# A change to a kernel

A Trainium2 kernel in Tile. Each change is traced through the code before it is run; then its result is given, and at the end why.

## The inputs

From the reference program:

~~~python
kernel_name = 'mk_metaformer_d4_conv_nhwc128_51fdf8'
~~~

The reference program's inputs, by name, type and shape:

~~~text
x: float32 [4, 64, 64, 128]
L0_conv_w_qkv: float32 [128, 384]
L0_conv_b_qkv: float32 [384]
L0_conv_w_dw: float32 [384, 1, 3, 3]
L0_conv_b_dw: float32 [384]
L0_conv_pconv_off_w: float32 [4, 32, 32, 3, 3]
L0_conv_w_off: float32 [4, 18, 128]
L0_conv_b_off: float32 [4, 18]
L0_conv_pconv_mask_w: float32 [32, 32, 3, 3]
L0_conv_w_mask: float32 [9, 128]
L0_conv_b_mask: float32 [9]
L0_conv_w_proj: float32 [128, 128]
L0_conv_b_proj: float32 [128]
L0_ffn_gate_w: float32 [64, 128]
L0_ffn_gate_b: float32 [64]
L0_ffn_weight1: float32 [64, 129, 512]
L0_ffn_weight2: float32 [64, 513, 128]
L1_conv_ln1_gamma: float32 [128]
L1_conv_ln1_beta: float32 [128]
L1_conv_w_gate_a: float32 [128, 128]
L1_conv_w_gate_b: float32 [128, 128]
L1_conv_w_a: float32 [128, 128]
L1_conv_w_b: float32 [128, 128]
L1_conv_ln2_gamma: float32 [128]
L1_conv_ln2_beta: float32 [128]
L1_conv_w_out: float32 [128, 128]
L1_conv_w_gate: float32 [128, 128]
L1_ffn_W: float32 [128, 128]
L1_ffn_V: float32 [128, 128]
L1_ffn_gamma: float32 [128]
L1_ffn_beta: float32 [128]
L2_conv_norm1_w: float32 [1]
L2_conv_norm1_b: float32 [1]
L2_conv_Kcw: float32 [1, 32, 32, 17, 2]
L2_conv_Ksw: float32 [32, 1]
L2_conv_Qcw: float32 [1, 32, 32, 17, 2]
L2_conv_Qsw: float32 [32, 1]
L2_conv_Vcw: float32 [1, 32, 32, 17, 2]
L2_conv_Vsw: float32 [32, 1]
L2_conv_Pcw: float32 [32, 1, 64, 33, 2]
L2_conv_Psw: float32 [1, 32]
L2_conv_attn_w: float32 [1]
L2_conv_attn_b: float32 [1]
L2_conv_norm2_w: float32 [1]
L2_conv_norm2_b: float32 [1]
L2_conv_m0cw: float32 [1, 1, 64, 33, 2]
L2_conv_m0sw: float32 [1, 1]
L2_conv_m1cw: float32 [1, 1, 64, 33, 2]
L2_conv_m1sw: float32 [1, 1]
L2_conv_mon_w: float32 [1]
L2_conv_mon_b: float32 [1]
L2_ffn_router_w: float32 [128, 8]
L2_ffn_router_b: float32 [8]
L2_ffn_expert_w: float32 [8, 128, 128]
L2_ffn_expert_b: float32 [8, 128]
L3_conv_W: float32 [128, 128]
L3_conv_b: float32 [128]
L3_conv_ln_g: float32 [32]
L3_conv_ln_b: float32 [32]
L3_conv_Wf: float32 [256, 128]
L3_conv_bf: float32 [128]
L3_conv_ln2_g: float32 [128]
L3_conv_ln2_b: float32 [128]
L3_ffn_router_w: float32 [128, 8]
L3_ffn_router_b: float32 [8]
L3_ffn_expert_w: float32 [8, 128, 128]
L3_ffn_expert_b: float32 [8, 128]
~~~

## The kernel

This version passes the check below. Parts that the changes do not touch are left out, as marked.

~~~python
import math
from contextlib import ExitStack
import numpy as np
import concourse.bass as bass
import concourse.tile as tile
from concourse import mybir
from concourse.masks import make_identity
F32 = mybir.dt.float32
I32 = mybir.dt.int32
AF = mybir.ActivationFunctionType
ALU = mybir.AluOpType
AX = mybir.AxisListType
PSUM = bass.MemoryType.PSUM
DRAM = bass.MemoryType.DRAM
# ... lines 15 to 77 left out
def deformable_general(k, x, y, w_qkv, b_qkv, w_dw, b_dw, pconv, w_offT, b_off, grid, w_proj, b_proj):
# ... lines 79 to 81 left out
    with ExitStack() as ctx:
        wp = ctx.enter_context(tc.tile_pool(name="df_w", bufs=1))
        big = ctx.enter_context(tc.tile_pool(name="df_b", bufs=1))
        sm = ctx.enter_context(tc.tile_pool(name="df_s", bufs=2))
        gat = ctx.enter_context(tc.tile_pool(name="df_g", bufs=2))
        ps = ctx.enter_context(tc.tile_pool(name="df_ps", bufs=2, space=PSUM))
        dr = ctx.enter_context(tc.tile_pool(name="df_d", bufs=1, space=DRAM))
# ... lines 89 to 310 left out
def window(ap, off, dims):
    return bass.AP(ap.tensor, ap.offset + off, [list(ap.ap[0])] + dims)
def stage_deformable(k, x, y, w_qkv, b_qkv, w_dw, b_dw, pconv, w_offT, b_off, grid, masks, w_proj, b_proj):
    nc, tc = k.nc, k.tc
    with ExitStack() as octx:
        dr = octx.enter_context(tc.tile_pool(name="da_d", bufs=1, space=DRAM))
        fp = octx.enter_context(tc.tile_pool(name="da_f", bufs=1))
# ... lines 318 to 326 left out
def deformable_project(k, fp, x, qd, kd, vd, od, w_qkv, b_qkv, w_dw, b_dw, pconv, w_offT, b_off):
    nc, tc = k.nc, k.tc
    HP = 66
    with ExitStack() as ctx:
        wp = ctx.enter_context(tc.tile_pool(name="dp_w", bufs=1))
        big = ctx.enter_context(tc.tile_pool(name="dp_b", bufs=1))
        sm = ctx.enter_context(tc.tile_pool(name="dp_s", bufs=2))
        ps = ctx.enter_context(tc.tile_pool(name="dp_ps", bufs=2, space=PSUM))
# ... lines 335 to 375 left out
        with tc.tile_pool(name="dp_z", bufs=1) as zp:
# ... lines 377 to 420 left out
        def depthwise(j, half):
            acc = [ps.tile([128, 8, 64], F32, tag=f"dw{g}", name=f"dw{g}", bufs=1) for g in range(4)]
# ... lines 423 to 433 left out
            for g in range(4):
                src = acc[g].rearrange("p y x -> p (y x)")
# ... lines 436 to 513 left out
        ei = fp.tile([1, 1], I32, tag="ei", name="ei")
        nc.vector.tensor_copy(ei, ef[:, 1:2])
        return nc.values_load(ei[0:1, 0:1], min_val=0, max_val=1)
def deformable_near(k, dr, x, y, qd, kd, vd, od, masks, w_proj, b_proj):
# ... lines 518 to 520 left out
    WB = [5, 9, 15, 21]
    CW = [w + 7 for w in W]
    PP = [12 * (15 + w) for w in W]
    with ExitStack() as ctx:
        wp = ctx.enter_context(tc.tile_pool(name="dn_w", bufs=1))
        sm = ctx.enter_context(tc.tile_pool(name="dn_s", bufs=2))
        ps = ctx.enter_context(tc.tile_pool(name="dn_ps", bufs=1, space=PSUM))
# ... lines 528 to 545 left out
        for i in range(2):
            As.append([wp.tile([128, 4, WB[g], 4, 3], F32, tag=f"A{i}{g}", name=f"A{i}{g}") for g in range(4)])
# ... lines 548 to 563 left out
        last, now, after = [None], [0], [None]
# ... lines 565 to 625 left out
        def product(T):
            accs[T] = [ps.tile([128, 12, CW[g]], F32, tag=f"S{g}", name=f"S{g}") for g in range(4)]
            i, qm, acc = T % 32, qms[T % 2], accs[T]
# ... lines 629 to 642 left out
        def copy_products(T):
            c, t = divmod(T, 4)
            acc = accs.pop(T)
            for g in range(4):
                after[0] = nc.scalar.copy(bands[c][g][:, :, t], acc[g].rearrange("p (a s) c -> p a s c", a=3))
        def attention(c):
# ... lines 649 to 668 left out
            wide = m.unsqueeze(2).to_broadcast([128, 4, 3, 4])
# ... lines 670 to 674 left out
        def spread(c):
            H = Hs.pop(c)
            lg, m, me, taps, wide, each = logits.pop(c)
            nc.scalar.activation(lg, lg, AF.Exp, scale=32 ** (-0.5))
            nc.vector.tensor_reduce(m, taps, axis=AX.XY, op=ALU.add)
            nc.vector.reciprocal(me, wide)
            nc.vector.tensor_tensor(lg, lg, each, op=ALU.mult)
            A = As[c % 2]
            for g in range(1, 4):
                for ty in range(3):
                    nc.vector.tensor_tensor(
                        window(A[g], ty, [[12 * DIL[g], 12], [3, 4], [12, 3]]), window(H, 432 * g + 144 * ty, [[12, 12], [3, 4], [1, 3]]),
                        window(lg, 36 * g + 12 * ty, [[1, 12], [0, 4], [0, 3]]), op=ALU.mult,
                    )
            for tx in range(3):
                nc.vector.tensor_tensor(
                    window(shared, 13 * tx, [[60, 12], [3, 4], [12, 3]]), window(H, 12 * tx, [[36, 12], [3, 4], [1, 3]]),
                    window(lg, tx, [[3, 12], [0, 4], [0, 3]]), op=ALU.mult,
                )
            nc.vector.tensor_reduce(
                window(A[0], 0, [[1, 3], [60, 4], [3, 20]]), window(shared, 0, [[240, 3], [60, 4], [3, 20], [1, 3]]), axis=AX.X, op=ALU.add
            )
# ... lines 697 to 856 left out
def stage_expert_choice(k, gate_wT, gate_b, weight1, bias1, weight2, bias2):
    nc, tc = k.nc, k.tc
    with ExitStack() as ctx:
        wp = ctx.enter_context(tc.tile_pool(name="ec_w", bufs=1))
        wst = ctx.enter_context(tc.tile_pool(name="ec_wst", bufs=3))
        big = ctx.enter_context(tc.tile_pool(name="ec_b", bufs=1))
        sm = ctx.enter_context(tc.tile_pool(name="ec_s", bufs=2))
        ps = ctx.enter_context(tc.tile_pool(name="ec_ps", bufs=2, space=PSUM))
# ... lines 865 to 882 left out
        def load(g):
            w1 = wst.tile([128, 4, 512], F32, tag="w1", name="w1")
            nc.sync.dma_start(w1, weight1[4 * g : 4 * g + 4, 0:128, :].rearrange("e d h -> d e h"))
            w2 = wst.tile([128, 4, 4, 128], F32, tag="w2", name="w2")
# ... lines 887 to 891 left out
        for pr in range(2):
# ... lines 893 to 925 left out
            mw.append(m)
# ... lines 927 to 949 left out
            for i in range(2):
                p = sm.tile([128, 64], F32, tag="p", name="p")
                nc.scalar.copy(p, pp[i])
# ... lines 953 to 955 left out
        for g in range(16):
            w1, w2 = weights.pop(g)
            ph = ps.tile([128, 512], F32, tag="psT", name="ph")
            for j in range(4):
                nc.tensor.matmul(ph[32 * j : 32 * j + 32, :], pooledT[:, 4 * g + j, :], w1[:, j, :], start=True, stop=True)
            hr = sm.tile([128, 512], F32, tag="xT", name="hr", bufs=3)
            nc.scalar.copy(hr, ph)
# ... lines 963 to 972 left out
            for c in range(4):
                for j in range(4):
                    nc.tensor.matmul(po[32 * j : 32 * j + 32, :], h[:, c, j, :], w2[:, j, c, :], start=(c == 0), stop=(c == 3))
# ... lines 976 to 982 left out
        for pr in range(2):
            o = outs[pr]
            nc.vector.tensor_tensor(o, o, b2, op=ALU.add)
            for g in range(8):
                for i in range(2):
                    b = 2 * pr + i
                    pr_ = slice(64 * i, 64 * i + 64)
# ... lines 990 to 996 left out
def prep_ffn0(w):
    w1, w2 = w["L0_ffn_weight1"], w["L0_ffn_weight2"]
    return {
        "e0_gate_wT": w["L0_ffn_gate_w"].T,
        "e0_gate_b": w["L0_ffn_gate_b"],
        "e0_weight1": w1,
        "e0_bias1": w1[:, 128, :].reshape(64, 128, 4).transpose(1, 0, 2),
        "e0_weight2": w2,
        "e0_bias2": w2[:, 512, :],
    }
def stage_triangle(k, ln1_gamma, ln1_beta, w_cat, ln2_gamma, ln2_beta, w_out, w_gate):
    nc, tc = k.nc, k.tc
    with ExitStack() as ctx:
        wp = ctx.enter_context(tc.tile_pool(name="tr_w", bufs=1))
        big = ctx.enter_context(tc.tile_pool(name="tr_b", bufs=1))
        sm = ctx.enter_context(tc.tile_pool(name="tr_s", bufs=3))
        ps = ctx.enter_context(tc.tile_pool(name="tr_ps", bufs=2, space=PSUM))
# ... lines 1014 to 1020 left out
        for i, v in enumerate((ln1_gamma, ln1_beta, ln2_gamma, ln2_beta)):
            nc.scalar.dma_start(vec[:, i : i + 1], v.unsqueeze(1))
        for pr in range(2):
# ... lines 1024 to 1043 left out
            for hf in range(2):
                ab = big.tile([128, 2, 64, 64], F32, tag="ab", name="ab")
                for i2 in range(32):
                    pa = ps.tile([128, 2, 256], F32, tag="psA", name="pa")
                    for ii in range(2):
                        i = 2 * i2 + ii
                        for im in range(2):
                            nc.tensor.matmul(
                                pa[64 * im : 64 * im + 64, ii, :], zT[:, im, 64 * i : 64 * i + 64], wc[:, hf, :],
# ... lines 1053 to 1059 left out
                for c8 in range(8):
                    for im in range(2):
                        rows = slice(64 * im, 64 * im + 64)
                        pu = ps.tile([128, 8, 64], F32, tag=("psU", "psV")[im], name=f"pu{im}")
# ... lines 1064 to 1069 left out
                        if im == 0:
                            nc.scalar.copy(dst, pu[rows])
                        else:
                            nc.vector.tensor_copy(dst, pu[rows])
            gate = lambda im, g: zT[:, im, 512 * g : 512 * g + 512].rearrange("p (t c) -> p t c", t=4)
            for im in range(2):
                for g in range(8):
                    pg = ps.tile([128, 4, 128], F32, tag="psA", name="pg")
                    for j in range(4):
                        t = 4 * g + j
                        nc.tensor.matmul(pg[:, j, :], zT[:, im, 128 * t : 128 * t + 128], wg, start=True, stop=True)
                    nc.scalar.activation(gate(im, g), pg, AF.Sigmoid)
# ... lines 1082 to 1090 left out
            for g in range(16):
                pt = ps.tile([128, 4, 128], F32, tag="psT", name="ptu")
                for jj in range(4):
                    j = 4 * g + jj
                    nc.vector.tensor_scalar(
                        u[:, j, :], u[:, j, :], mv[:, j, 0:1], rs[:, j : j + 1], op0=ALU.subtract, op1=ALU.mult
# ... lines 1097 to 1102 left out
            for im in range(2):
                b = 2 * pr + im
                for g in range(8):
                    po = ps.tile([128, 4, 128], F32, tag="psU", name="po")
                    for j in range(4):
                        t = 4 * g + j
                        nc.tensor.matmul(
                            po[:, j, :], uT[:, im, 2 * t : 2 * t + 2, :].rearrange("p i j -> p (i j)"), wo,
                            start=True, stop=True,
                        )
                    s = gate(im, g)
# ... lines 1114 to 1124 left out
def stage_recurrent(k, wT, w, vT, gamma, beta):
    nc, tc = k.nc, k.tc
    L, NCH, WARM = 32, 128, 16
    with ExitStack() as ctx:
        wp = ctx.enter_context(tc.tile_pool(name="rc_w", bufs=1))
        big = ctx.enter_context(tc.tile_pool(name="rc_b", bufs=1))
        sm = ctx.enter_context(tc.tile_pool(name="rc_s", bufs=2))
        ps = ctx.enter_context(tc.tile_pool(name="rc_ps", bufs=2, space=PSUM))
# ... lines 1133 to 1144 left out
        for b in range(4):
            mv, rstd = k.ln_stats(sm, b, k.eps5)
            for g in range(8):
# ... lines 1148 to 1152 left out
                nc.scalar.copy(xT[:, :, b, 16 * g : 16 * g + 16], pt.rearrange("p (c l) -> p l c", l=L))
# ... lines 1154 to 1164 left out
        nc.vector.tensor_tensor(bias, gb[:, 1:2], bias, op=ALU.subtract)
# ... lines 1166 to 1172 left out
        def step(l, s, prev, dst=None):
            if dst is None:
                dst = sm.tile([128, 2, NCH], F32, tag=f"y{s}", name="y", bufs=3)
            acc = ps.tile([128, 2, NCH], F32, tag=f"acc{s}", name="acc")
            nc.tensor.matmul(acc, wsT, xT[:, l, 2 * s : 2 * s + 2, :], start=True, stop=prev is None)
            if prev is not None:
                nc.tensor.matmul(acc, vt, prev, start=False, stop=True)
            nc.scalar.activation(dst, acc, AF.Sigmoid, bias=bias)
# ... lines 1181 to 1194 left out
        for s in range(2):
            b2 = slice(2 * s, 2 * s + 2)
            d = sm.tile([128, 2, NCH - 1], F32, tag=f"y{s}", name="d", bufs=3)
            nc.vector.tensor_tensor(d, ys[:, b2, 0 : NCH - 1, L - 1], begin[:, b2, 1:NCH], op=ALU.subtract)
# ... lines 1199 to 1224 left out
def stage_fourier(k, a):
    nc, tc = k.nc, k.tc
    with ExitStack() as octx:
        wp = octx.enter_context(tc.tile_pool(name="fo_w", bufs=1))
        dr = octx.enter_context(tc.tile_pool(name="fo_d", bufs=1, space=DRAM))
        def load(pool, name, shape, src=None, eng=None):
            t = pool.tile(shape, F32, tag=name, name=name)
            (eng or nc.sync).dma_start(t, a[name] if src is None else src)
            return t
        dy = load(wp, "dy", [128, 256])
        fw = load(wp, "fw", [128, 8, 66])
        dxi = load(wp, "dxi", [66, 256])
        dyi = load(wp, "dyi", [128, 2, 128])
        blk = load(wp, "blk64", [128, 128])
        par = {}
        for n in ("norm1_w", "norm1_b", "attn_w", "attn_b", "norm2_w", "norm2_b", "mon_w", "mon_b", "m0sw", "m1sw"):
            par[n] = wp.tile([128, 1], F32, tag=n, name=n)
            nc.scalar.dma_start(par[n], a[n].partition_broadcast(128))
        actx = octx.enter_context(ExitStack())
        attp = actx.enter_context(tc.tile_pool(name="fo_at", bufs=1))
        att = attp.tile([128, 2, 32, 64], F32, tag="att", name="att")
        dup = attp.tile([128, 64], F32, tag="dup", name="dup")
        pvw = attp.tile([128, 2, 32], F32, tag="pvw", name="pvw")
        mvs = [wp.tile([128, 32], F32, tag=f"mean{b}", name=f"mean{b}") for b in range(4)]
        rss = [wp.tile([128, 32], F32, tag=f"rstd{b}", name=f"rstd{b}") for b in range(4)]
# ... lines 1250 to 1256 stand in the diff
                v = natural(d, b, g)[n]
                if out:
                    eng.dma_start(v, t[64 * n : 64 * n + 64])
                else:
                    eng.dma_start(t[64 * n : 64 * n + 64], v)
        with ExitStack() as ctx:
            fp = ctx.enter_context(tc.tile_pool(name="fo_x", bufs=1))
# ... lines 1264 to 1269 left out
            with ExitStack() as ctx2:
                tp = ctx2.enter_context(tc.tile_pool(name="fo_t", bufs=1))
                rp = ctx2.enter_context(tc.tile_pool(name="fo_r", bufs=1))
                sm = ctx2.enter_context(tc.tile_pool(name="fo_s", bufs=2))
                ps = ctx2.enter_context(tc.tile_pool(name="fo_ps", bufs=2, space=PSUM))
                full = [128, 17, 32]
                work = lambda i, name, shape=(17, 32): tp.tile([128, *shape], F32, tag=f"t{i}", name=name)
                sgn = load(tp, "sgn", [128, 17])
                msk = load(tp, "msk", [128, 4, 17])
                v, ev, sw = {}, {}, {}
                for n in "qk":
                    sw[n] = tp.tile([128, 32], F32, tag=n + "sw", name=n + "sw")
# ... lines 1282 to 1286 left out
                sw["v"] = tp.tile([128, 2], F32, tag="vsw", name="vsw")
                for r in range(4):
                    for i, n in enumerate(("psw", "vsw")):
                        nc.scalar.dma_start(sw["v"][32 * r : 32 * r + 32, i : i + 1], a[n].unsqueeze(1))
                for i, n in enumerate(("psw", "vsw")):
# ... lines 1292 to 1294 left out
                tt = lambda o, l, r, op: nc.vector.tensor_tensor(o, l, r, op=op)
                def score_factors():
                    sb = sgn.unsqueeze(2).to_broadcast(full)
                    for n in "qk":
                        for part in "ri":
                            w0, w1 = v[n + part], v[n + part + "m"]
                            if part == "i":
                                tt(w1, w1, sb, ALU.mult)
                            tt(w0, w0, w1, ALU.add)
                            nc.vector.tensor_scalar(w0, w0, 0.5, None, op0=ALU.mult)
                            if part == "r":
                                tt(w0, w0, sw[n].unsqueeze(1).to_broadcast(full), ALU.add)
                    t = v["qrm"]
                    for i, (d, l, r) in enumerate(((al, "qr", "kr"), (al, "qi", "ki"), (be, "qr", "ki"), (be, "qi", "kr"))):
                        o = d if i % 2 == 0 else t
                        tt(o, v[l], v[r], ALU.mult)
                        tt(o, o, msk[:, i].unsqueeze(2).to_broadcast(full), ALU.mult)
                        if i % 2 == 1:
                            tt(d, d, t, ALU.add)
                def value_loads():
                    for i, n in enumerate(("vr", "vrm", "vi", "vim", "pr", "pi", "sgv")):
                        ev[n] = work(i, "e" + n, (528,))
                        nc.sync.dma_start(ev[n], bass.AP(a[n].tensor, a[n].offset, [[528, 4], [2112, 32], [1, 528]]))
                def value_factors():
                    tt(ev["vr"], ev["vr"], ev["vrm"], ALU.add)
                    nc.vector.tensor_scalar(ev["vr"], ev["vr"], 0.5, None, op0=ALU.mult)
                    tt(ev["vim"], ev["vim"], ev["sgv"], ALU.mult)
                    tt(ev["vi"], ev["vi"], ev["vim"], ALU.add)
# ... lines 1323 to 1329 stand in the diff
                        tt(t2, ev["pi"], r, ALU.mult)
                        tt(t, t, t2, sign)
# ... lines 1332 to 1339 stand in the diff
                    nc.vector.tensor_copy(mvs[b], mv[:, :, 0])
                    nc.vector.tensor_copy(rss[b], r)
                    s = sm.tile([128, 32], F32, tag="s", name="s")
                    nc.vector.tensor_tensor(s, r, r, op=ALU.mult)
                    nc.vector.tensor_tensor(s, s, mv[:, :, 1], op=ALU.mult)
                    pv = ps.tile([128, 32], F32, tag="pv", name="pv")
# ... lines 1346 to 1354 left out
                    for g in range(8):
# ... lines 1356 to 1361 left out
                        for hf in range(2):
# ... lines 1363 to 1366 left out
                            nc.scalar.copy(
                                rt[:, i0 : i0 + 4].rearrange("p n c y -> p (n c y)"), pr.rearrange("p j c -> p (j c)")
                            )
                    for q in range(2):
                        for w, dst in ((4, xsp), (6, xsw)):
                            px = ps.tile([128, 8, 64], F32, tag="px", name="px")
                            for c in range(2):
                                for e in range(2):
                                    nc.tensor.matmul(
                                        px[64 * e : 64 * e + 64], fw[:, w + c, 0:64],
# ... lines 1377 to 1379 left out
                            if w == 4:
                                nc.scalar.copy(o, px)
                            else:
                                nc.vector.tensor_copy(o, px)
                    ny = sm.tile([128, 3, 32], F32, tag="ny", name="ny")
                    nc.gpsimd.memset(ny, 0.0)
                    for q in range(8):
                        px = ps.tile([128, 4, 2, 33], F32, tag="pt", name="pxt")
                        for j in range(4):
                            for c in range(2):
                                for e in range(2):
                                    mark = nc.tensor.matmul(
                                        px[64 * e : 64 * e + 64, j].rearrange("p c m -> p (c m)"), rt[:, :, c, 32 * e + 4 * q + j], fw[:, c, :],
                                        start=(c == 0), stop=(c == 1),
# ... lines 1394 to 1400 stand in the diff
                            m0 = 132 * (8 * e + q)
                            nc.scalar.dma_start(
                                xtd[b, :, :, m0 : m0 + 132], xt[64 * e : 64 * e + 64].rearrange("p c y m -> p c (y m)")
                            )
                    nc.vector.tensor_copy(ny[:, 2], ny[:, 0])
# ... lines 1406 to 1413 left out
            with tc.tile_pool(name="fo_psh", bufs=1, space=PSUM) as ps:
                ph_ = ps.tile([64, 256], F32, tag="ph", name="ph")
                nc.tensor.matmul(ph_, herm, col, start=True, stop=True)
                nc.vector.tensor_copy(xsp[0:64, 16], ph_)
            with ExitStack() as ctx2:
                yp = ctx2.enter_context(tc.tile_pool(name="fo_y", bufs=3))
                ps = ctx2.enter_context(tc.tile_pool(name="fo_pss", bufs=2, space=PSUM))
                for hg in range(4):
                    hs = slice(8 * hg, 8 * hg + 8)
                    acc = [ps.tile([128, 8, 64], F32, tag=f"acc{bp}", name=f"acc{bp}") for bp in range(2)]
                    for g in range(17):
# ... lines 1425 to 1436 left out
                        for i in range(2):
                            for b in range(4):
                                nc.tensor.matmul(
                                    acc[b // 2][64 * (b % 2) : 64 * (b % 2) + 64], xsp[0:n, g, 64 * b : 64 * b + 64],
                                    ys[i][0:n, :, 64 * b : 64 * b + 64], start=(g == 0 and i == 0), stop=(g == 16 and i == 1),
                                )
                    for bp in range(2):
                        o = att[:, bp, hs, :]
                        m = yp.tile([128, 8, 1], F32, tag="m", name="m")
                        nc.vector.tensor_reduce(m, acc[bp], axis=AX.X, op=ALU.max)
                        nc.vector.tensor_tensor(o, acc[bp], m.to_broadcast([128, 8, 64]), op=ALU.subtract)
                        nc.scalar.activation(o, o, AF.Exp)
                        nc.vector.tensor_reduce(m, o, axis=AX.X, op=ALU.add)
                        nc.vector.reciprocal(m, m)
                        nc.vector.tensor_tensor(o, o, m.to_broadcast([128, 8, 64]), op=ALU.mult)
        php = octx.enter_context(tc.tile_pool(name="fo_ph", bufs=1))
        ph = php.tile([128, 2, 64, 66], F32, tag="ph", name="ph")
# ... lines 1454 to 1465 stand in the diff
                wps = sm.tile([128, 16, 64], F32, tag="wps", name="wps", bufs=1)
                for i in range(2):
                    r = slice(64 * i, 64 * i + 64)
                    nc.vector.tensor_tensor(
                        wps[r], dup[r].unsqueeze(1).to_broadcast([64, 16, 64]),
                        pvw[r, 0, :].rearrange("p (h i) -> p h i", i=2)[:, :, i : i + 1].to_broadcast([64, 16, 64]), op=ALU.mult,
                    )
                for bp in range(2):
                    for q in range(4):
                        pt = ps.tile([128, 4, 128], F32, tag="pt", name="pt")
                        for j in range(4):
                            hp = 4 * q + j
                            nc.tensor.transpose(
                                pt[:, j, :], att[:, bp, 2 * hp : 2 * hp + 2, :].rearrange("p h s -> p (h s)"), k.ident
                            )
                        nc.scalar.copy(attT[:, bp, 4 * q : 4 * q + 4, :], pt)
                for bp in range(2):
                    pt = ps.tile([128, 128], F32, tag="pt", name="pta")
                    for hp in range(16):
                        for i in range(2):
                            r = slice(64 * i, 64 * i + 64)
                            nc.tensor.matmul(pt[r, r], wps[:, hp, :], attT[:, bp, hp, r], start=(hp == 0), stop=(hp == 15))
                    a1T = sm.tile([128, 128], F32, tag="a1T", name="a1T")
                    nc.gpsimd.memset(a1T, 0.0)
                    for i in range(2):
                        r = slice(64 * i, 64 * i + 64)
                        nc.vector.tensor_copy(a1T[r, r], pt[r, r])
                    pair = lambda d: d[2 * bp : 2 * bp + 2].rearrange("b t f -> (b t) f")
                    for q in range(4):
                        xc = sm.tile([128, 2048], F32, tag="xc", name="xc")
                        nc.sync.dma_start(xc, pair(xnd)[:, 2048 * q : 2048 * q + 2048])
                        oc = sm.tile([128, 2048], F32, tag="oc", name="oc")
                        for j in range(4):
                            po = ps.tile([128, 512], F32, tag="po", name="po")
                            nc.tensor.matmul(po, a1T, xc[:, 512 * j : 512 * j + 512], start=True, stop=True)
                            (nc.scalar.copy, nc.vector.tensor_copy)[j % 2](oc[:, 512 * j : 512 * j + 512], po)
                        nc.scalar.dma_start(pair(psd)[:, 2048 * q : 2048 * q + 2048], oc)
# ... lines 1503 to 1554 stand in the diff
            ps = ctx.enter_context(tc.tile_pool(name="fo_psm", bufs=3, space=PSUM))
            mw = []
            s66 = load(bp_, "s66", [66, 1])
            for i in range(2):
                mr = load(bp_, f"m{i}r", [66, 64])
                mi = load(bp_, f"m{i}i", [66, 64])
                nc.vector.tensor_scalar(mi, mi, s66, None, op0=ALU.mult)
                mw.append((mr, mi))
            nbs = []
            for b in range(4):
                nb = bp_.tile([128, 32], F32, tag=f"nb{b}", name=f"nb{b}")
                nc.vector.scalar_tensor_tensor(nb, mvs[b], -1.0, rss[b], op0=ALU.mult, op1=ALU.mult)
                nbs.append(nb)
            tile4 = lambda tag, bufs: sm.tile([128, 4, 128], F32, tag=tag, name=tag, bufs=bufs)
            four = lambda tag: sm.tile([128, 4], F32, tag=tag, name=tag, bufs=8)
            def inverse(left):
                r = sm.tile([128, 2, 4, 128], F32, tag="ir", name="ir", bufs=5)
                for hf in range(2):
# ... lines 1573 to 1575 left out
                    (nc.scalar.copy, nc.vector.tensor_copy)[hf](
# ... lines 1577 to 1583 left out
            def spectral(src, wr, wi):
                r = sm.tile([128, 8, 2, 64], F32, tag="ir", name="fr", bufs=5)
                for hf in range(2):
                    pr = ps.tile([128, 2, 256], F32, tag="pr", name="prf")
                    for j in range(2):
                        nc.tensor.matmul(pr[:, j, :], src[:, 2 * hf + j, :], dy, start=True, stop=True)
                    nc.scalar.copy(
# ... lines 1591 to 1594 left out
                for w, m in ((0, wr), (2, wi)):
# ... lines 1596 to 1600 left out
                    ys.append(y)
# ... lines 1602 to 1605 left out
            def image_stats(src):
                mv = sm.tile([128, 4, 2], F32, tag="mv", name="mv", bufs=8)
                for j in range(4):
                    st = sm.tile([128, 6], F32, tag="st", name="st", bufs=8)
                    nc.vector.bn_stats(st, src[:, j, :])
# ... lines 1611 to 1616 left out
                nc.vector.tensor_tensor(d, mv[:, :, 0], mean, op=ALU.subtract)
# ... lines 1618 to 1633 left out
            def apply(dst, src, scale, bias):
                for j in range(4):
                    nc.scalar.activation(
                        dst[:, j, :], src[:, j, :], AF.Identity, bias=bias[:, j : j + 1], scale=scale[:, j : j + 1]
# ... lines 1638 to 1680 left out
            def groups():
                for b in range(4):
                    pT = bp_.tile([66, 64, 64], F32, tag="pT", name="pT")
                    rows = slice(64 * (b % 2), 64 * (b % 2) + 64)
                    for q in range(8):
                        pt = ps.tile([66, 8, 64], F32, tag="pr", name="ptp")
                        for j in range(8):
                            nc.tensor.transpose(pt[:, j, :], ph[rows, b // 2, 8 * q + j, :], k.ident[rows, rows])
                        nc.scalar.copy(pT[:, :, 8 * q : 8 * q + 8].rearrange("p n y -> p y n"), pt)
# ... lines 1690 to 1692 left out
            while True:
                if rounds % 5 == 0 and waiting is not None:
# ... lines 1695 to 1697 left out
                    else:
                        active.append(n)
# ... lines 1700 to 1705 left out
def prep_conv2(w):
# ... lines 1707 to 1713 left out
    d["dy"] = np.einsum("ij,ycx->iyjcx", eye2, np.stack([cy, -sy], 1)).reshape(128, 256)
# ... lines 1715 to 1717 left out
    fl = lambda m: m.reshape(128, 66)
# ... lines 1719 to 1729 left out
    d["herm"] = np.zeros((64, 64))
# ... lines 1731 to 1733 left out
    d["m0sw"], d["m1sw"] = g("m0sw").reshape(1), g("m1sw").reshape(1)
    def modes(m0, m1):
        o = np.zeros((2, 2, 32, 17, m0.shape[2]))
        for c, m in enumerate((m0, m1)):
            o[:, c, :, :16] = m[:32].reshape(32, 16, 2, -1).transpose(2, 0, 1, 3)
        o = o.reshape(128, 17, -1)
# ... lines 1740 to 1743 left out
    for n in "qk":
        cw = g(n.upper() + "cw")[0]
        for i, part in enumerate("ri"):
            m = np.zeros((33, 32, 32), np.float32)
            m[:17] = cw[..., i].transpose(2, 1, 0)
            mm = m.copy()
            mm[0] = m[0][(-np.arange(32)) % 32]
            d[n + part], d[n + part + "m"] = rows(m), rows(mm)
        d[n + "sw"] = g(n.upper() + "sw").reshape(32)
# ... lines 1753 to 1759 left out
    ws = wm.copy()
# ... lines 1761 to 1765 left out
    for i, part in enumerate("ri"):
        m = np.zeros((32, 64, 33), np.float32)
        m[:, :16, :17] = cw[:, :16, :, i]
        m[:, 48:, :17] = cw[:, 16:, :, i]
        mm = m.copy()
        mm[:, :, 0] = m[:, (-np.arange(64)) % 64, 0]
        d["v" + part], d["v" + part + "m"] = m.reshape(32, 2112), mm.reshape(32, 2112)
        d["p" + part] = g("Pcw")[:, 0, :, :, i].reshape(32, 2112)
    sgv = np.ones((32, 64, 33))
# ... lines 1775 to 1784 stand in the diff
            d[f"m{j}{part}"] = np.concatenate([m[..., i].T, m[..., i].T])
    d["s66"] = np.concatenate([-np.ones((33, 1)), np.ones((33, 1))])
    return {"c2_" + n: np.asarray(v, np.float32) for n, v in d.items()}
def stage_moe(k, router_w, router_b, expert_w, bias_blk, n):
    nc, tc = k.nc, k.tc
    with ExitStack() as ctx:
        wp = ctx.enter_context(tc.tile_pool(name=f"moe_w{n}", bufs=1))
        big = ctx.enter_context(tc.tile_pool(name=f"moe_b{n}", bufs=2))
        ps = ctx.enter_context(tc.tile_pool(name=f"moe_ps{n}", bufs=2, space=PSUM))
# ... lines 1794 to 1815 left out
        def prepare(b, out):
# ... lines 1817 to 1821 left out
            for h in range(2):
                hs = slice(16 * h, 16 * h + 16)
# ... lines 1824 to 1832 left out
                for g in range(4 * h, 4 * h + 4):
# ... lines 1834 to 1841 left out
                    nc.scalar.copy(yT[:, 512 * g : 512 * g + 512], pt)
# ... lines 1843 to 1854 left out
            nc.vector.tensor_tensor(d, m1, m2, op=ALU.subtract)
# ... lines 1856 to 1869 left out
            nc.scalar.copy(gT.rearrange("p h t -> p (h t)"), pt[:, 0:256])
            out.append((yT, gate, gT))
# ... lines 1872 to 1880 left out
        for b in range(4):
            yT, gate, gT = ready[b]
            gen = prepare(b + 1, ready) if b < 3 else None
            for g in range(8):
# ... lines 1885 to 1891 left out
                for j in range(4):
# ... lines 1893 to 1899 left out
                    xt = k.xs[b][:, t, :]
                    for e in range(4):
                        nc.vector.scalar_tensor_tensor(
                            xt, pe[0][:, e, :], gate[:, t, e : e + 1], xt, op0=ALU.mult, op1=ALU.add
# ... lines 1904 to 1912 left out
def stage_pair_attention(k, w, bvec, ln_g, ln_b, wf, bf, ln2_g, ln2_b, blk32):
    nc, tc = k.nc, k.tc
    with ExitStack() as octx:
        wp = octx.enter_context(tc.tile_pool(name="pa_w", bufs=1))
        dr = octx.enter_context(tc.tile_pool(name="pa_d", bufs=2, space=DRAM))
# ... lines 1918 to 1928 left out
        for i, v in enumerate((bvec, ln_g, ln_b)):
# ... lines 1930 to 1936 left out
        nc.vector.tensor_tensor(cen, k.ident, blk, op=ALU.subtract)
# ... lines 1938 to 1946 left out
        with tc.tile_pool(name="pa_ps0", bufs=1, space=PSUM) as ps, tc.tile_pool(name="pa_s0", bufs=1) as sm:
# ... lines 1948 to 1952 left out
            wide = sm.tile([128, 128], F32, tag="wide", name="wide")
            nc.vector.tensor_copy(wide, vec[:, 2:3].to_broadcast([128, 128]))
            pb = ps.tile([128, 128], F32, tag="pb", name="pb")
            nc.tensor.matmul(pb, wide, wft[:, 1, :], start=True, stop=True)
# ... lines 1957 to 1961 left out
        sm = octx.enter_context(tc.tile_pool(name="pa_s", bufs=2))
# ... lines 1963 to 1971 left out
        def project(b, ps, xd, pd, mv, rstd, nb):
# ... lines 1973 to 1976 left out
            def first(g):
# ... lines 1978 to 1987 left out
                nc.scalar.copy(xTs[g], pt)
                nc.sync.dma_start(xd[:, 512 * g : 512 * g + 512], xTs[g])
            def second(g):
                xT, c8 = xTs.pop(g), slice(8 * g, 8 * g + 8)
# ... lines 1992 to 2006 left out
            def third(g):
                c8 = slice(8 * g, 8 * g + 8)
# ... lines 2009 to 2020 left out
            def fourth(g):
                pv = ps.tile([128, 8, 64], F32, tag="B", name="pv")
                nc.tensor.matmul(pv, blk, sqs.pop(g), start=True, stop=True)
                nc.scalar.activation(pn[:, 8 * g : 8 * g + 8, :], pv, AF.Ln, bias=k.eps5)
            for i in range(8 + 3):
                for lag, f in enumerate((first, second, third, fourth)):
# ... lines 2027 to 2029 left out
            for g in range(8):
                c8 = slice(8 * g, 8 * g + 8)
# ... lines 2032 to 2036 left out
        def weights(ps, wd, zd, pT, pn, p2):
            rs = [big.tile([128, 2, 16, 64], F32, tag="rs", name="rs", bufs=4) for _ in range(4)]
            turn = [0]
            def products(hp, src):
                for a1 in range(2):
                    for half in range(2):
                        po = [ps.tile([128, 8, 64], F32, tag=t, name="po") for t in (("h0", "h1"), ("A", "B"))[turn[0] % 2]]
                        turn[0] += 1
                        for j in range(8):
                            for i in range(2):
                                hr = slice(64 * hp + 32 * i, 64 * hp + 32 * i + 32)
                                for a2 in range(2):
                                    a = 4 * (8 * half + j) + 2 * a2 + a1
                                    nc.tensor.matmul(
                                        po[i][64 * a2 : 64 * a2 + 64, j, :], src[hr, :, a], src[hr, a, :], start=True, stop=True
                                    )
                        at = (slice(None), a1, slice(8 * half, 8 * half + 8))
                        for i in range(2):
                            yield i, at, po[i]
            for hp in range(2):
                for i, at, po in products(hp, pT):
                    nc.scalar.activation(rs[2 * hp + i][at], po, AF.Square, scale=1.0 / 32.0)
                for i, at, po in products(hp, p2):
                    t = rs[2 * hp + i][at]
                    nc.vector.tensor_tensor(t, po, t, op=ALU.subtract)
# ... lines 2062 to 2068 left out
            for hp in range(2):
                pair = sixteen(("X3", "X2")[hp], [2, 2, 16, 64], "s")
                s = [pair[:, i] for i in range(2)]
                run = [sm.tile([128, 512], F32, tag="sq", name="run") for _ in range(2)]
                wide = lambda t: t.rearrange("p (v y) -> p v y", y=64)
                for n, (i, at, po) in enumerate(products(hp, pn)):
                    nc.scalar.copy(s[i][at], po)
                    if n >= 2:
                        nc.vector.tensor_tensor(wide(run[i]), po, wide(run[i]) if n >= 4 else s[i][:, 0, 0:8], op=ALU.max)
# ... lines 2078 to 2085 left out
                for i in range(2):
                    nc.vector.tensor_tensor(flat(s[i]), flat(s[i]), mx[:, i : i + 1, :].to_broadcast([128, 32, 64]), op=ALU.subtract)
                    nc.scalar.activation(s[i], s[i], AF.Exp, scale=1.0 / math.sqrt(32.0))
                pzs = []
                for i in range(2):
                    pzs.append(ps.tile([128, 8, 64], F32, tag=f"h{i}", name="pz"))
                    for n in range(4):
                        nc.tensor.matmul(pzs[i], both, flat(s[i])[:, 8 * n : 8 * n + 8, :], start=(n == 0), stop=(n == 3))
                for g in range(2):
                    c8 = slice(8 * g, 8 * g + 8)
                    for i in range(2):
                        nc.vector.tensor_tensor(s[i][:, :, c8], s[i][:, :, c8], rs[2 * hp + i][:, :, c8], op=ALU.mult)
                        for a2 in range(2):
                            (nc.sync, nc.scalar)[a2].dma_start(
                                wd[2 * hp + i, 2 * a2 : 2 * a2 + 2, :, c8].rearrange("a x g y -> x a (g y)"),
                                s[i][64 * a2 : 64 * a2 + 64, :, c8].rearrange("p u v y -> p u (v y)"),
                            )
                for i in range(2):
                    nc.vector.tensor_reduce(z[:, i, :], pzs[i].rearrange("p v y -> p y v"), axis=AX.X, op=ALU.add)
                    nc.vector.reciprocal(z[:, i, :], z[:, i, :])
                    nc.sync.dma_start(zd[2 * hp + i], z[0:64, i, :])
            R.append(sixteen("X1", [8, 8, 64], "R1"))
            nc.gpsimd.memset(R[1], 0.0)
            return R
        def load_left(n, pd):
            xg, half = divmod(n, 2)
# ... lines 2112 to 2118 left out
        def combine(b, xd, pd, wd, zd, Rs):
            with tc.tile_pool(name="pa_cp", bufs=1, space=PSUM) as ps:
                def load_right(n):
                    R = Rs[n % 2]
                    xg, half = divmod(n, 2)
# ... lines 2124 to 2133 left out
                acc, out, lxs, zxs = {}, {}, {}, {}
                def spread(i):
                    u0, c = groups[i]
                    c2 = (4, 3)[i % 2]
                    S = ps.tile([128, c2, 512], F32, tag=f"S{c2}", name="S")
                    for j in range(c):
                        n, u = divmod(u0 + j, 32)
                        if u == 31 and n + 2 < 16:
                            pending.append(n + 2)
                        ag, h = divmod(u, 4)
                        r = slice(32 * h, 32 * h + 32)
                        nc.tensor.matmul(
                            S[:, j, :], Ls[n % 2][r, ag, :], Rs[n % 2][r, ag].rearrange("p x y -> p (x y)"), start=True, stop=True
                        )
                    while pending:
                        load_right(pending[0])
                        load_left(pending.pop(), pd)
                    t = big.tile([128, 4, 512], F32, tag="rs", name="t", bufs=4)
                    qf = q4.rearrange("p g h y -> p (g h) y")
                    cut = min(c, 64 - u0 % 64)
                    for j0, j1 in ((0, cut), (cut, c)):
                        if j0 < j1:
                            q0 = (u0 + j0) % 64
                            nc.vector.tensor_tensor(
                                t[:, j0:j1].rearrange("p u (x y) -> p u x y", x=8), S[:, j0:j1].rearrange("p u (x y) -> p u x y", x=8),
                                qf[:, q0 : q0 + j1 - j0].unsqueeze(2).to_broadcast([128, j1 - j0, 8, 64]), op=ALU.mult,
                            )
                    out[i] = t
                def gather(i):
                    u0, c = groups[i]
                    t = out.pop(i)
                    for j in range(c):
                        xg, u = divmod(u0 + j, 64)
                        h = u % 4
                        if u == 0:
                            acc[0] = ps.tile([128, 512], F32, tag="acc", name="acc")
# ... lines 2170 to 2180 left out
                    po = ps.tile([128, 4, 128], F32, tag="acc", name="pof")
# ... lines 2182 to 2275 left out
~~~

## The check

Each version is built for the chip and then run in the instruction-level simulator with its race detector on. The run must end, and the outputs must be finite and agree with the reference within bounds. A version can fail by a data race, a semaphore race, a deadlock, NaN or inf, wrong values, a read of memory that it has not written, or a refusal by the build. The simulator fills memory that was never written with NaN and refuses most reads of bytes that still belong to an earlier tile. Tile gives a tile its slot at its first write; tiles of one tag take their slots in the order in which the code first writes them, while other ready work may be reordered; a deadlock over slots is found when the kernel is built.

## Change 1, to the kernel above

~~~diff
--- before.py
+++ after.py
@@ -1250,7 +1250,7 @@
         xnd = dr.tile([4, 64, 8192], F32, tag="xnd", name="xnd")
         psd = dr.tile([4, 64, 8192], F32, tag="psd", name="psd")
         xtd = dr.tile([4, 64, 3, 2112], F32, tag="xtd", name="xtd")
-        ed = dr.tile([32, 16, 2, 132], F32, tag="ed", name="ed")
+        ed = dr.tile([32, 16, 3, 132], F32, tag="ed", name="ed")
         natural = lambda d, b, g: d[b, 8 * g : 8 * g + 8, :].rearrange("(t n) (y x) -> n y t x", n=2, x=128)
         def natural_dma(eng, d, b, g, t, out):
             for n in range(2):
@@ -1323,7 +1323,7 @@
                     nc.vector.tensor_scalar(ev["vi"], ev["vi"], 0.5, None, op0=ALU.mult)
                     u, t, t2 = ev["vrm"], ev["vim"], ev["sgv"]
                     nc.vector.tensor_scalar(u, ev["vr"], sw["v"][:, 1:2], None, op0=ALU.add)
-                    eo = tp.tile([128, 4, 2, 132], F32, tag="eo", name="eo")
+                    eo = tp.tile([128, 4, 3, 132], F32, tag="eo", name="eo")
                     q4 = lambda x: x.rearrange("p (q m) -> p q m", q=4)
                     for c, (l, r, sign) in enumerate(((u, ev["vi"], ALU.subtract), (ev["vi"], u, ALU.add))):
                         tt(t, ev["pr"], l, ALU.mult)
@@ -1332,8 +1332,11 @@
                         nc.vector.scalar_tensor_tensor(
                             eo[:, :, c, :], q4(ev["vr" if c == 0 else "vi"]), sw["v"][:, 0:1], q4(t), op0=ALU.mult, op1=ALU.add
                         )
+                    re, im, plus = eo[:, :, 0], eo[:, :, 1], eo[:, :, 2]
+                    tt(plus, re, im, ALU.add)
+                    tt(im, im, re, ALU.subtract)
                     nc.sync.dma_start(
-                        bass.AP(ed.tensor, ed.offset, [[1056, 4], [4224, 32], [1, 1056]]), eo.rearrange("p q c m -> p (q c m)")
+                        bass.AP(ed.tensor, ed.offset, [[1584, 4], [6336, 32], [1, 1584]]), eo.rearrange("p q c m -> p (q c m)")
                     )
                 for b in range(4):
                     mv, r = k.ln_stats(sm, b, k.eps6)
@@ -1394,7 +1397,7 @@
                                     )
                         xt = sm.tile([128, 3, 4, 33], F32, tag="xt", name="xt", bufs=3)
                         nc.scalar.copy(xt[:, 1:3].rearrange("p c y m -> p y c m"), px)
-                        nc.vector.tensor_scalar(xt[:, 0], px[:, :, 1, :], -1.0, None, op0=ALU.mult)
+                        nc.gpsimd.tensor_tensor(xt[:, 0], xt[:, 1], xt[:, 2], op=ALU.add)
                         r = slice(0, 64) if q < 4 else slice(64, 128)
                         nc.vector.tensor_copy(ny[r, 0:2, 4 * q : 4 * q + 4], px[r, :, :, 32].rearrange("p y c -> p c y"))
                         for e in range(2):
@@ -1454,12 +1457,19 @@
         with ExitStack() as ctx:
             vp = ctx.enter_context(tc.tile_pool(name="fo_v", bufs=1))
             attT = vp.tile([128, 2, 16, 128], F32, tag="attT", name="attT")
-            e4 = vp.tile([128, 16, 2, 132], F32, tag="e", name="e")
-            for r in range(4):
-                nc.scalar.dma_start(e4[32 * r : 32 * r + 32], ed)
-            sel = vp.tile([128, 16, 128], F32, tag="sel", name="sel")
-            for r in range(4):
-                nc.sync.dma_start(sel[32 * r : 32 * r + 32], a["sel"])
+            ep = ctx.enter_context(tc.tile_pool(name="fo_e", bufs=3))
+            factors = {}
+            def load_factors(n):
+                q, half = divmod(n, 2)
+                t = ep.tile([128, 8, 3, 132], F32, tag="e", name="e")
+                for i in range(2):
+                    (nc.sync, nc.scalar)[i].dma_start(
+                        t[64 * i : 64 * i + 64].rearrange("p h c m -> p h (c m)"),
+                        bass.AP(ed.tensor, ed.offset + (16 * half + i) * 6336 + 396 * q, [[0, 64], [2 * 6336, 8], [1, 396]]),
+                    )
+                factors[n] = t
+            for n in range(2):
+                load_factors(n)
             with ExitStack() as ctx2:
                 sm = ctx2.enter_context(tc.tile_pool(name="fo_as", bufs=2))
                 ps = ctx2.enter_context(tc.tile_pool(name="fo_psa", bufs=2, space=PSUM))
@@ -1503,52 +1513,40 @@
             with ExitStack() as ctx2:
                 sm = ctx2.enter_context(tc.tile_pool(name="fo_vs", bufs=2))
                 ps = ctx2.enter_context(tc.tile_pool(name="fo_psv", bufs=2, space=PSUM))
-                def spread(i):
-                    q, hp = divmod(2 * i, 16)
-                    pes[i] = []
-                    for j in range(2):
-                        r = slice(32 * ((hp + j) % 4), 32 * ((hp + j) % 4) + 32)
-                        pe = ps.tile([128, 2, 132], F32, tag=f"pe{j}", name="pe")
-                        nc.tensor.matmul(
-                            pe.rearrange("p c m -> p (c m)"), sel[r, hp + j, :], e4[r, q].rearrange("p c m -> p (c m)"), start=True, stop=True
-                        )
-                        pes[i].append(pe)
-                pes = {}
-                spread(0)
-                for q in range(16):
+                def images(q):
                     xt = sm.tile([128, 4, 3, 132], F32, tag="xt", name="xtl")
                     for d in range(2):
                         for b in range(4):
                             (nc.sync, nc.scalar)[d].dma_start(
                                 xt[64 * d : 64 * d + 64, b], xtd[b, :, :, 132 * q : 132 * q + 132]
                             )
-                    acc = [ps.tile([128, 264], F32, tag=f"acc{bp}", name=f"acc{bp}") for bp in range(2)]
-                    for hp2 in range(8):
-                        if 8 * q + hp2 < 127:
-                            spread(8 * q + hp2 + 1)
-                        for j, pe in enumerate(pes.pop(8 * q + hp2)):
-                            hp = 2 * hp2 + j
-                            w1 = sm.tile([128, 4, 2, 132], F32, tag="w1", name="w1", bufs=3)
-                            w2 = sm.tile([128, 4, 2, 132], F32, tag="w2", name="w2", bufs=4)
-                            ei = sm.tile([128, 1, 132], F32, tag="ei", name="ei", bufs=3)
-                            nc.scalar.copy(ei, pe[:, 1:2])
-                            nc.gpsimd.tensor_tensor(
-                                w2[:, 2:4], xt[:, 2:4, 0:2], window(ei, 0, [[0, 2], [0, 2], [1, 132]]), op=ALU.mult
+                    return xt
+                for q in range(16):
+                    xt = images(q)
+                    acc = [ps.tile([128, 3, 132], F32, tag=f"acc{bp}", name=f"acc{bp}") for bp in range(2)]
+                    for hp in range(16):
+                        n = 2 * q + hp // 8
+                        if hp % 8 == 0 and n + 2 < 32:
+                            load_factors(n + 2)
+                        e = factors[n]
+                        w = sm.tile([128, 4, 3, 132], F32, tag="w", name="w", bufs=4)
+                        wide = lambda b: window(e, 396 * (hp % 8), [[0, b], [132, 3], [1, 132]])
+                        nc.gpsimd.tensor_tensor(w[:, 3:4], xt[:, 3:4], wide(1), op=ALU.mult)
+                        nc.vector.tensor_tensor(w[:, 0:3], xt[:, 0:3], wide(3), op=ALU.mult)
+                        for b in range(4):
+                            nc.tensor.matmul(
+                                acc[b // 2][64 * (b % 2) : 64 * (b % 2) + 64].rearrange("p c m -> p (c m)"),
+                                attT[:, b // 2, hp, 64 * (b % 2) : 64 * (b % 2) + 64],
+                                w[:, b].rearrange("p c m -> p (c m)"), start=(hp == 0), stop=(hp == 15),
                             )
-                            nc.vector.tensor_tensor(w1, xt[:, :, 1:3], window(pe, 0, [[0, 4], [0, 2], [1, 132]]), op=ALU.mult)
-                            nc.vector.tensor_tensor(w2[:, 0:2], xt[:, 0:2, 0:2], window(pe, 132, [[0, 2], [0, 2], [1, 132]]), op=ALU.mult)
-                            for w, src in ((0, w1), (1, w2)):
-                                for b in range(4):
-                                    nc.tensor.matmul(
-                                        acc[b // 2][64 * (b % 2) : 64 * (b % 2) + 64],
-                                        attT[:, b // 2, hp, 64 * (b % 2) : 64 * (b % 2) + 64],
-                                        src[:, b].rearrange("p c m -> p (c m)"), start=(hp == 0 and w == 0), stop=(hp == 15 and w == 1),
-                                    )
                     for bp in range(2):
-                        nc.scalar.copy(
-                            ph[:, bp, 4 * q : 4 * q + 4, :].rearrange("p y (c m) -> p c y m", c=2),
-                            acc[bp].rearrange("p (c y m) -> p c y m", c=2, y=4),
-                        )
+                        k1 = sm.tile([128, 132], F32, tag="k1", name="k1")
+                        nc.scalar.copy(k1, acc[bp][:, 0])
+                        for c, op in ((0, ALU.subtract), (1, ALU.add)):
+                            nc.vector.tensor_tensor(
+                                ph[:, bp, 4 * q : 4 * q + 4, 33 * c : 33 * c + 33], k1.rearrange("p (y m) -> p y m", y=4),
+                                acc[bp][:, 2 - c].rearrange("p (y m) -> p y m", y=4), op=op,
+                            )
         with ExitStack() as ctx:
             bp_ = ctx.enter_context(tc.tile_pool(name="fo_b", bufs=1))
             sm = ctx.enter_context(tc.tile_pool(name="fo_m", bufs=2))
@@ -1775,10 +1773,6 @@
     sgv[:, :, 0] = -1.0
     d["sgv"] = sgv.reshape(32, 2112)
     d["psw"], d["vsw"] = g("Psw").reshape(32), g("Vsw").reshape(32)
-    sel = np.zeros((32, 16, 2, 64))
-    for h in range(32):
-        sel[h, h // 2, h % 2] = 1.0
-    d["sel"] = sel.reshape(32, 16, 128)
     for j in range(2):
         m = g(f"m{j}cw")[0, 0]
         for i, part in enumerate("ri"):
~~~

### Trace

1. The hunks in diff order.
- `ed` goes from `[32,16,2,132]` to `[32,16,3,132]` (DRAM).
- `eo` in `tp` goes from two planes to three.
- Two vector ops form `plus` and rewrite `im`. The store to `ed` gets strides 1584/6336.
- `xt[:, 0]` is now a GpSimd sum of `xt[:, 1]` and `xt[:, 2]`.
- `e4` and `sel` go; pool `fo_e` (bufs=3, tag `e`) and `load_factors` arrive.
- `spread`, `pes`, tags `pe0/pe1`, `w1`, `w2` and `ei` go. `images`, tag `w` (bufs=4), tag `k1` and `acc` as `[128,3,132]` arrive.
- The output `sel` is dropped from `prep_conv2`.

2. Algebra. Does three-product multiplication with rewritten planes give the same result? `tt(plus, re, im, ALU.add)` reads the old `im`; then `tt(im, im, re, ALU.subtract)` leaves im−re. Planes are [re, im−re, re+im], and `xt` is [xr+xi, xr, xi]. The accumulated planes are k1=(xr+xi)re, k2=xr(im−re), k3=xi(re+im). The evacuation uses `acc[bp][:, 2 - c]`: c=0 gives k1−k3 = xr·re−xi·im, and c=1 gives k1+k2 = xi·re+xr·im. Both match the removed formula.

3. `ed` addressing. Partition 32r+h writes 1584 elements at 1584r+6336h. One partition holds 4·3·132=1584 elements, and 4·1584=6336 is one channel. The last end is 3·1584+31·6336+1584=202752=32·6336, the whole tensor. The block for (h, q) begins at 6336h+396q.

4. `load_factors`. For n=0, i=0 the offset is 0, step 12672 over 8: channels 0,2,...,14. For i=1 they are 1,3,...,15. For n=1 (half=1) they start at 16. For n=31: q=15, half=1, i=1 starts at channel 17, offset 5940, and its last run ends at 31·6336+5940+396=202752, in bounds. Channel 2hp+i lands on partition half i, matching `attT`, whose transposes put `(h s)` on partitions. The zero step is on a source, which the Trainium skill permits as a broadcast. Each row's destination is contiguous and named once.

5. Slots of `e`. Before the loop n=0 and n=1 take two slots. At q=0, hp=0, tile 2 takes the third; at hp=8, n=1, tile 3 needs tile 0's slot, whose multiplies were all issued in hp 0..7. At n=29 tile 31 is loaded; at n=30 and 31 the guard stops. Does a load wait on something behind itself? Its predecessors' reads depend on `attT`, on earlier loads and on the previous `w` slots, all ahead in code order. No cycle appears.

6. GpSimd sum in the transform. Operands are `xt[:, 0]`, `xt[:, 1]`, `xt[:, 2]`, all SBUF; the ScalarE copy writes planes 1 and 2 first, so bytes are written before the read. It no longer reads PSUM, which GpSimd cannot touch. The store of all three planes follows. Tile derives these dependencies from tile accesses. `ny` still reads `px` directly.

7. Multiplies. `wide(1)` has shape [128,1,3,132] and `wide(3)` [128,3,3,132]; both match the slices of `xt` and `w`. GpSimd writes image 3 and VectorE images 0..2, so all of `w` is written before the four matmuls. `xt` is filled by eight DMAs, `64 * d` and four b.

8. PSUM. One `acc` slot is 3·132·4=1584 bytes, within 2 KiB; two tags with two buffers take four banks, against eight before. A matmul has 396 output columns. Images b=0,1 write partition halves 0..63 and 64..127, disjoint quadrants, so each half's `start` at hp=0 leaves the other's bits alone. Each half has sixteen matmuls, first `start`, last `stop`. The final subtraction takes `k1` from SBUF and one `acc` operand from PSUM, as the VectorE rule requires.

9. SBUF during the value stage. Does the bigger `e` ring fit? The local part before was 16384 (`attT`) + 16896 (`e4`) + 8192 (`sel`) = 41472, plus `xt` 2·6336=12672, `w1` 3·4224=12672, `w2` 4·4224=16896, `ei` 3·528=1584: 43824. Total 85296. After: 16384 + 3·12672=38016, so 54400; plus `xt` 12672, `w` 4·6336=25344, `k1` 2·528=1056: 39072. Total 93472, which is 8176 more.

10. What stays allocated beneath it. `ph` is 2·64·66·4=33792. `attp` holds `att` 16384, `dup` 256, `pvw` 256: 16896; no close of `actx` stands between `att` and this block in the printed run. `wp` holds `dy` 1024, `fw` 2112, `dxi` 1024, `dyi` 1024, `blk` 512, ten scalars at 32 padded bytes = 320, and eight means and rstds = 1024: 7040. `k.xs` is used as `k.xs[b][:, t, :]` with 32 t and 128 columns, four images: 65536, which the statistics of this stage read through `k.ln_stats`. `k.ident` adds 512 and two eps scalars 64.

11. Sum. The base is 65536+576+7040+16896+33792=123840. Before: 123840+85296=209136. After: 123840+93472=217312. The Trainium skill puts usable SBUF at about 208 KiB per partition after the descriptor scratch, 212992 bytes. The old version leaves 3856; the new one is 4320 over. The residence of `k.xs` is set up in omitted lines, so the base is inferred from its uses. The old total lying just under the bound agrees with that inference.

12. The earlier block with `fo_as`: 123840+54400+ `wps` 4096, `xc` 16384, `oc` 16384, `a1T` 1024 = 216128, also above 212992, and that block is allocated first. Its former value was 203200. `eo` grows by 2112 in `fo_t`, whose total cannot be formed.

13. Weighing. Algebra, addressing, ring order, PSUM groups and operand rules close. The one open place is space: the three-deep factor ring takes both later blocks past the usable partition size on the printed numbers. It would be met at the build, before any run. The forecast is a refusal for lack of SBUF, with doubt remaining because the resident images and the exact limit rest on omitted lines.

Verdict before the run: the build refuses it (chance of passing: 42 in 100).

### Result

The version was refused by the build.

~~~text
ValueError: Not enough space for pool "fo_as" with 37 kb per partition, max_allocated=0 in MemoryType.SB. There was 31.65625 kb per partition left
  Pool allocated at kernel.py:1474
  line 2267, in kernel: body(nc, tc, x, out, parts)
  line 2236, in body: with ExitStack() as ctx:
~~~

## Trying a fix

Step 12 found this fault: its `wps`, `xc`, `oc` and `a1T` total 37888 bytes, the message's 37 kb for `fo_as`. The message's 31.65625 kb is 32416 bytes, so 5472 are missing. The third 12672-byte buffer of `fo_e` covers that and the later `fo_vs`.

~~~diff
--- before.py
+++ after.py
@@ -1458,5 +1458,5 @@
             vp = ctx.enter_context(tc.tile_pool(name="fo_v", bufs=1))
             attT = vp.tile([128, 2, 16, 128], F32, tag="attT", name="attT")
-            ep = ctx.enter_context(tc.tile_pool(name="fo_e", bufs=3))
+            ep = ctx.enter_context(tc.tile_pool(name="fo_e", bufs=2))
             factors = {}
             def load_factors(n):
@@ -1527,6 +1527,4 @@
                     for hp in range(16):
                         n = 2 * q + hp // 8
-                        if hp % 8 == 0 and n + 2 < 32:
-                            load_factors(n + 2)
                         e = factors[n]
                         w = sm.tile([128, 4, 3, 132], F32, tag="w", name="w", bufs=4)
@@ -1540,4 +1538,6 @@
                                 w[:, b].rearrange("p c m -> p (c m)"), start=(hp == 0), stop=(hp == 15),
                             )
+                        if hp % 8 == 7 and n + 2 < 32:
+                            load_factors(n + 2)
                     for bp in range(2):
                         k1 = sm.tile([128, 132], F32, tag="k1", name="k1")
~~~

With two buffers 45088 bytes remain, against 37888 for `fo_as` and, with `k1` padded to 544, 39104 for `fo_vs`. Each load now follows the last multiply of the tile whose slot it takes, so it waits on nothing written later, and tile n + 1 is already loaded. All 32 tiles are still loaded once. The remaining risk is a fault the space refusal hid, such as a pool in left-out lines or accuracy of the three-product form. Chance of passing: 88 in 100.

The patched version passed the check.

The run confirms that the space now suffices and that no deadlock or race appears with two slots; the patched version was not run on a chip. The patch cures the fault. It gives up the third factor buffer: a load can start only once the multiplies of the tile two before have finished, though the next tile is already requested. The later load position was not tested apart from the smaller ring.

## Why change 1 failed

The deciding rule, that a pool must fit into what the open pools leave, comes from the message. Before the change, `e4` (16896) and `sel` (8192) took 25088 bytes where three factor slots take 38016. With those 12928 bytes back, 45344 would be left for `fo_as`, which fits.

On a chip. The build refuses this version, so no program exists and nothing reaches a chip.

The trace in hindsight. The forecast was right, and step 12 decided it. The remaining space was overstated: steps 10 and 11 imply 34752 bytes left before `fo_as`, which is 2336 more than the message gives, from lines not printed or a different limit. Step 9 also leaves out the padding to 32 bytes that step 10 applies: a slot of `ei` or `k1` takes 544 bytes, not 528, so its totals are 85344 and 93504, a difference of 8160. With both corrections, step 11's "leaves 3856" should be 1472 and "4320 over" should be 6688, and the overrun in step 12 is 5472, not 3136. The residence of `k.xs` was inferred from its uses, since its set-up stands in left-out lines, as step 11 says. No run reported the overrun of the value block, because the build stopped earlier; the patched version leaves room for both blocks. The result settles the doubt about the refusal, but not what the exact limit is.

To carry over. When a change makes the pools that are open ahead of an existing block larger, add the growth to the total of every block opened while they stay open, including blocks that do not use them.
